# A change to a kernel

A Trainium2 kernel in raw Bass. Each change is traced through the code before it is run; then its result is given, and at the end why.

## The inputs

From the reference program:

~~~python
kernel_name = 'mk_xattn_ffn_d1_seqx_r8_f4d3d4'
~~~

The reference program's inputs, by name, type and shape:

~~~text
x: float32 [64, 64, 256]
ctx_512: float32 [64, 64, 64]
L0_xattn_Wq: float32 [2048, 256]
L0_xattn_w_kc_q: float32 [16, 128, 192]
L0_xattn_w_kc_kv: float32 [16, 128, 64]
L0_xattn_W_qr: float32 [16, 192, 64]
L0_xattn_W_kr: float32 [16, 64, 64]
L0_xattn_Wo: float32 [256, 2048]
L0_ffn_w1: float32 [1024, 256]
L0_ffn_w2: float32 [256, 1024]
~~~

## The kernel

This version passes the check below. Parts that the changes do not touch are left out, as marked.

~~~python
from contextlib import ExitStack
import numpy as np
import concourse.bass as bass
from concourse import mybir
F32 = mybir.dt.float32
F32R = mybir.dt.float32r
BF16 = mybir.dt.bfloat16
I32 = mybir.dt.int32
ALU = mybir.AluOpType
ACT = mybir.ActivationFunctionType
AX = mybir.AxisListType
P = 128
B, S, D = 64, 64, 256
L, DC = 64, 64
H, K = 16, 128
DCQ, R = 192, 64
F = 1024
HP = H // 2
KC = D // P
FC = F // P
NT = B * S // P
BB = 4
NB = B // BB
TB = BB * S
SLOTS = HP * 2
MAGIC = 1.5 * 2.0 ** 23
EPS_LN = 1e-5
EPS_Q = 1e-5
EPS_N = 1e-12
GT = 4
NG = NT // GT
GR = 4
GB = 4
QR = 8
QC = 16
CUBIC = 8.0 / 3.0
RSQRT_SCALE = -0.5 / CUBIC ** 3
RSQRT_OPS = 9
RSTD_STEPS = RSQRT_OPS + 3
KR = 8
YR = 4
GB = 4
LAST = NT + 7
NORM_STEPS = RSQRT_OPS + 4
def build(nc, x, kv, wq, wk_t, wqr, wkr_t, wkv, wo_t, w1_t, w2_t, consts, out):
    with ExitStack() as ctx:
        place = [(nc.sbuf_base + 63) // 64 * 64]
        def sb(name, shape, dt, at=None):
            size = int(np.prod(shape[1:])) * (2 if dt == BF16 else 4)
            where = place[0] if at is None else at[0]
            assert where + size <= nc.sbuf_top, name
            t = nc.alloc_sbuf_tensor_at(name, list(shape), dt, offset=where)
# ... lines 53 to 57 left out
        bh = sb("bh", [P, HP, D], F32R)
        bl = sb("bl", [P, HP, D], F32R)
        em = sb("em", [P, 2, P], F32R)
        ident = sb("ident", [P, P], F32)
        ones = sb("ones", [P, P], F32)
        w1q = sb("w1q", [P, KC, F], BF16)
        w2q = sb("w2q", [P, FC, D], BF16)
# ... lines 65 to 72 left out
        stat, amax, scl = [sb(n, [P, NB + 1, 4], F32) for n in ("stat", "amax", "scl")]
# ... lines 74 to 88 left out
        red = sb("red", [P, 2, P], F32, at)
# ... lines 90 to 94 left out
        ch = sb("ch", [P, 2, HP, P], F32R, at)
        cl = sb("cl", [P, 2, HP, P], F32R, at)
        cr = sb("cr", [P, HP, P], F32, at)
# ... lines 98 to 108 left out
        yo = sb("yo", [P, 2, D], F32, at)
# ... lines 110 to 113 left out
        qt = sb("qt", [P, 2, FC, P], BF16, at)
# ... lines 115 to 136 left out
        ps = [ctx.enter_context(nc.psum_tensor(f"ps{i}", [P, 512], F32)) for i in range(4)]
        hps = [ctx.enter_context(nc.psum_tensor(f"hps{i}", [P, 1024], F32)) for i in range(2)]
        bank = [ps[0][:, :], ps[1][:, :], ps[2][:, :], ps[3][:, :],
                hps[0][:, 0:512], hps[0][:, 512:1024], hps[1][:, 0:512], hps[1][:, 512:1024]]
        QB, CB, SB, T, O = bank[0:2], bank[2:4], bank[4:6], bank[6], bank[7]
        fw = [T[:, 3 * P + 4 * i:3 * P + 4 * i + 4] for i in range(3)]
        gm = [T[:, 3 * P + 16 + 2 * i:3 * P + 18 + 2 * i] for i in range(2)]
        rinv_d = nc.dram_tensor("rinv_d", [2, 2, 2, 512], F32, kind="Internal").ap()
        names = []
        names += """qr_loaded qr_last_loaded k_loaded k_last_loaded kr_loaded wq_loaded0 wq_loaded1 kv_loaded consts_loaded x_loaded0 x_loaded1
            x_loaded2 x_loaded3 wkv_loaded w1_loaded w2_loaded wo_loaded kv_swapped shift_rows0 shift_rows1 rinv_stored0 rinv_stored1
            rinv_spread xqt_turned0 xqt_turned1 gqt_turned0 gqt_turned1 out_stored0 out_stored1""".split()
        names += """const_set shift_zeroed t_made t_copied d_made d_copied at_made at_copied a_made a_hi a_lo_done rope_steps rope_done kvt_made
            kvt_copied_first bn_stats bn_means x_sums rstd_steps""".split()
        names += """b_made b_hi_done b_lo_done w_abs_sums w_totals w_mean_steps w_scaled w_clipped w_ternary""".split()
        names += """x_normed xt_made xt_hi xt_lo queries q_copied scores quad_maxima red_turned row_maxima shifted exp_done
            quad_sums rinv_steps contexts ctx_divided ctx_hi ctx_lo projected residuals x_centred x_squared x_maxima""".split()
        names += """x_scale_steps x_scaled x_rounded hidden gelu_done g_squared g_maxima
            g_scale_steps norm_steps g_scaled g_rounded products outputs kvt_turned kvt_copied""".split()
        sem = {n: ctx.enter_context(nc.semaphore(n)) for n in names}
        def at_least(e, s, value):
            if value > 0:
                e.wait_ge(s, value)
        def rsqrt(e, v, y, a, t, out, done, n):
            def step(ins, wait=True):
                nonlocal n
                n = n + 1
                ins.then_inc(done, 1)
                if wait:
                    e.wait_ge(done, n)
# ... lines 167 to 176 left out
        XPARTS = [0, 4, 16, 24, NT]
        XLOADS = [0, 4, 16, 24, NT]
# ... lines 179 to 189 left out
        def reciprocal_deviations(dve, part):
            c = slice(XPARTS[part], XPARTS[part + 1])
            w = XPARTS[part + 1] - XPARTS[part]
            v, t, r = [T[:, 3 * P + 32 + 16 * i:3 * P + 32 + 16 * i + w] if part else nw[2 + i][:, 0:w] for i in range(3)]
            y, a = nw[0][:, 0:w], nw[1][:, 0:w]
            n = part * RSTD_STEPS + 1
            at_least(dve, sem["rstd_steps"], n - 1)
            if part < 2:
                dve.wait_ge(sem["bn_means"], XPARTS[part + 1])
                dve.tensor_scalar(v, mv[:, c, 1], EPS_LN, None, ALU.add).then_inc(sem["rstd_steps"], 1)
            else:
                dve.wait_ge(sem["x_sums"], 2 * (XPARTS[part + 1] - XPARTS[2]))
                dve.tensor_scalar(v, mv[:, c, 1], 1.0 / D, EPS_LN, ALU.mult, ALU.add).then_inc(sem["rstd_steps"], 1)
            dve.wait_ge(sem["rstd_steps"], n)
            n = rsqrt(dve, v, y, a, t, r, sem["rstd_steps"], n)
            dve.tensor_scalar(rstd[:, c], r, RSQRT_SCALE, None, ALU.mult).then_inc(sem["rstd_steps"], 1)
            dve.wait_ge(sem["rstd_steps"], n + 1)
            dve.scalar_tensor_tensor(out=nmean[:, c], in0=mv[:, c, 0], scalar=-1.0 if part < 2 else 1.0, in1=rstd[:, c], op0=ALU.mult, op1=ALU.mult).then_inc(sem["rstd_steps"], 1)
# ... lines 208 to 211 left out
        def wide(t):
            return t.unsqueeze(1).to_broadcast([P, B // 2, t.shape[-1]])
# ... lines 214 to 217 left out
        def tile(t):
            return 0 <= t < NT
        def turns(n):
            return range(4 * ((n + 2) // 4), 4 * ((n + 2) // 4) + 4) if n % 4 == 2 and n + 2 < NT else ()
        FOLD = [CB[0], CB[1], O, O]
        USES = [("x", 0), ("q", 0, 0), ("q", 0, 1), ("x", 1), ("q", 0, 2), ("q", 0, 3)]
# ... lines 224 to 228 left out
                USES.append(("q", k, b))
            if n % 2 and k + 1 < NB:
                USES.append(("x", k + 1))
            if k < NB:
                USES.append(("q", k, b + 1))
            if turns(n):
                USES.append(("k", (n + 2) // 4))
            if n % 2 and tile(n - 5):
                USES += [("h", n - 5, 0), ("h", n - 5, 1)]
        def hscale(a, t):
            return a[:, t // 2, t % 2:t % 2 + 1]
        def gscale(a, t):
            return a[:, t // 2 + 1, 2 + t % 2:3 + t % 2]
        def turn_bank(*use):
            return QB[USES.index(use) % 2]
        def free_bank(pe, *use):
            n = USES.index(use)
            if n >= 2:
                kind, a, *b = USES[n - 2]
                if kind == "q":
                    pe.wait_ge(sem["q_copied"], 4 * a + b[0] + 1)
                if kind == "x":
                    pe.wait_ge(sem["xt_lo"], a + 1)
                if kind == "h":
                    pe.wait_ge(sem["gelu_done"], 2 * a + b[0] + 1)
                if kind == "k":
                    pe.wait_ge(sem["kvt_copied"], a)
        DB = [bank[4], bank[5], bank[0], bank[1]]
        AT = [bank[2], bank[3], bank[6], bank[7]]
        AB = [bank[4], bank[5], bank[2], bank[3]]
        def norm_x(pool, t):
            at_least(pool, sem["xt_made"], t // 2)
            if t in XPARTS[1:4]:
                pool.wait_ge(sem["rstd_steps"], (XPARTS.index(t) + 1) * RSTD_STEPS)
            pool.tensor_scalar(xn[:, t % 2, :], xs[:, t, :], rstd[:, t:t + 1], nmean[:, t:t + 1], ALU.mult, ALU.add).then_inc(sem["x_normed"], 1)
        def x_hi(act, k):
            act.wait_ge(sem["xt_made"], k + 1)
# ... lines 266 to 274 left out
        def x_lo(dve, k):
            dve.wait_ge(sem["xt_hi"], k + 1)
            dve.tensor_tensor(xl[:, k % 2, :, :].rearrange("p c t -> p (c t)"), turn_bank("x", k),
                              xh[:, k % 2, :, :].bitcast(F32).rearrange("p c t -> p (c t)"), ALU.subtract).then_inc(sem["xt_lo"], 1)
        with nc.Block() as block:
            @block.sync
            def _(sp):
                def shift_rows(u):
                    p = u % 2
                    sp.wait_ge(sem["row_maxima"], u + 1)
                    at_least(sp, sem["shifted"], 2 * (u - 1))
                    for gg in range(2):
                        sp.dma_start(shift[BB * gg:BB * gg + 2, p, :].bitcast(F32).rearrange("b (k s) -> b k s", s=32),
                                     nmax[:, p, 32 * gg:32 * gg + 32].bitcast(F32)).then_inc(sem[f"shift_rows{p}"], 16)
                def rinv_rows(u):
                    p = u % 2
                    sp.wait_ge(sem["rinv_steps"], 2 * u + 2)
                    at_least(sp, sem["rinv_spread"], 32 * (u - 1))
                    for b in range(2):
                        sp.dma_start(rinv_d[p, b, :, :].rearrange("g (k s) -> k g s", s=32),
                                     ri[64 + 16 * b:64 + 16 * b + 16, p, :].rearrange("k (g s) -> k g s", s=32)).then_inc(sem[f"rinv_stored{p}"], 16)
                def rinv_spread(u):
                    p = u % 2
                    sp.wait_ge(sem[f"rinv_stored{p}"], 32 * (u // 2 + 1))
                    at_least(sp, sem["ctx_divided"], 2 * u)
                    for half in range(2):
                        rows = rinv_d[p, :, :, :].rearrange("b g n -> (b g) n")[half:4 - half:3 - 2 * half, :]
                        sp.dma_start(rb[64 * half:64 * half + 64, :, :], rows.partition_broadcast(64)).then_inc(sem["rinv_spread"], 16)
                def turn_x(t):
                    sp.wait_ge(sem["x_rounded"], t + 1)
                    at_least(sp, sem["hidden"], 2 * (t - 1))
                    sp.dma_start_transpose(xqt[:, t % 2, :, :], xq[:, t % 2, :]).then_inc(sem[f"xqt_turned{t % 2}"], 16)
                def turn_g(t):
                    sp.wait_ge(sem["g_rounded"], t + 1)
                    at_least(sp, sem["products"], t - 1)
                    sp.dma_start_transpose(qt[:, t % 2, :, :], qb[:, t % 2, :]).then_inc(sem[f"gqt_turned{t % 2}"], 16)
                def store(t):
                    sp.wait_ge(sem["outputs"], t + 1)
                    sp.dma_start(out[:, t, :], yo[:, t % 2, :]).then_inc(sem[f"out_stored{t % 2}"], 16)
                sp.dma_start(wqr_a[:, :, :], wqr[0:P, :, :]).then_inc(sem["qr_loaded"], 16)
                sp.dma_start(wqr_b[0:R, :, :], wqr[P:DCQ, 0:HP, :]).then_inc(sem["qr_last_loaded"], 16)
                sp.dma_start(wk_b[0:R, :, :], wk_t[P:DCQ, 0:HP, :]).then_inc(sem["k_last_loaded"], 16)
                sp.dma_start(xs[:, 0:XLOADS[1], :], x[:, 0:XLOADS[1], :]).then_inc(sem["x_loaded0"], 16)
                sp.dma_start(wkr_s[0:R, :, :], wkr_t).then_inc(sem["kr_loaded"], 16)
                sp.dma_start(cst[:, 0:2 * DC + 2 * P], consts[:, 0:2 * DC + 2 * P]).then_inc(sem["consts_loaded"], 16)
                sp.dma_start(kv_s[:, :, :], kv).then_inc(sem["kv_loaded"], 16)
                sp.dma_start(id_c, consts[:, 2 * DC + 2 * BB * P:]).then_inc(sem["consts_loaded"], 16)
                sp.dma_start(wq_s[:, HP:H, :], wq[:, HP:H, :]).then_inc(sem["wq_loaded1"], 16)
                sp.dma_start(xs[:, XLOADS[1]:XLOADS[2], :], x[:, XLOADS[1]:XLOADS[2], :]).then_inc(sem["x_loaded1"], 16)
                sp.wait_ge(sem["t_made"], 1)
                sp.dma_start(wkv_s[:, :, :], wkv).then_inc(sem["wkv_loaded"], 16)
                sp.dma_start(wo_s[:, :, :], wo_t).then_inc(sem["wo_loaded"], 16)
                sp.wait_ge(sem["rope_done"], 1)
                sp.dma_start(kvs[0:DC, :, :], kvn[DC:P, 0:NT, :]).then_inc(sem["kv_swapped"], 16)
                sp.dma_start(kvs[DC:P, :, :], kvn[0:DC, 0:NT, :]).then_inc(sem["kv_swapped"], 16)
                sp.dma_start(xs[:, XLOADS[2]:XLOADS[3], :], x[:, XLOADS[2]:XLOADS[3], :]).then_inc(sem["x_loaded2"], 16)
                sp.dma_start(w1_s[:, :, :], w1_t.rearrange("(a p) n -> p a n", p=P)).then_inc(sem["w1_loaded"], 16)
                for n in range(LAST + 1):
                    if tile(n - 7):
                        turn_g(n - 7)
                    if tile(n):
                        shift_rows(n)
                    if tile(n - 1):
                        rinv_rows(n - 1)
                    if n % 2 and tile(n - 5):
                        turn_x(n - 5)
                        turn_x(n - 4)
                    if tile(n - 1):
                        rinv_spread(n - 1)
                    if n == 1:
                        sp.dma_start(w2_s[:, :, :], w2_t.rearrange("(a p) n -> p a n", p=P)).then_inc(sem["w2_loaded"], 16)
                    if n == 2:
                        sp.dma_start(xs[:, XLOADS[3]:XLOADS[4], :], x[:, XLOADS[3]:XLOADS[4], :]).then_inc(sem["x_loaded3"], 16)
                    if tile(n - 8):
                        store(n - 8)
                sp.wait_ge(sem["out_stored0"], 16 * (NT // 2))
                sp.wait_ge(sem["out_stored1"], 16 * (NT // 2))
            @block.gpsimd
            def _(pool):
                def ctx_lo(u, b):
                    pool.wait_ge(sem["ctx_hi"], 2 * u + b + 1)
                    at_least(pool, sem["projected"], u - 1)
                    pool.tensor_tensor(cl[:, u % 2, :, b * S:(b + 1) * S], cr[:, :, b * S:(b + 1) * S],
                                       ch[:, u % 2, :, b * S:(b + 1) * S].bitcast(F32), ALU.subtract).then_inc(sem["ctx_lo"], 1)
                def centre(t):
                    pool.wait_ge(sem["residuals"], t + 1)
                    at_least(pool, sem["x_squared"], t - YR + 1)
                    at_least(pool, sem["x_maxima"], t - YR + 1)
                    at_least(pool, sem["x_scaled"], t - YR + 1)
                    pool.tensor_scalar(yc[:, t % YR, :], xs[:, t, :], -float(D), xsum[:, t:t + 1], ALU.mult, ALU.add).then_inc(sem["x_centred"], 1)
                def x_round(t):
                    pool.wait_ge(sem["x_scale_steps"], 2 * (t // 2 + 1))
                    at_least(pool, sem["x_rounded"], t)
                    pool.tensor_scalar(xa[:, :], yc[:, t % YR, :], c1[:, t:t + 1], MAGIC, ALU.mult, ALU.add).then_inc(sem["x_scaled"], 1)
                    pool.wait_ge(sem["x_scaled"], t + 1)
                    at_least(pool, sem[f"xqt_turned{t % 2}"], 16 * (t // 2))
                    pool.tensor_scalar(xq[:, t % 2, :], xa[:, :], 1.0, -MAGIC, ALU.mult, ALU.add).then_inc(sem["x_rounded"], 1)
                def g_round(t):
                    if t == 0:
                        pool.wait_ge(sem["w_ternary"], 2)
                    pool.wait_ge(sem["g_scale_steps"], 2 * (t // 2 + 1))
                    at_least(pool, sem["g_rounded"], t)
                    pool.tensor_scalar(tq[:, :], g[:, t % GB, :], c2[:, t:t + 1], MAGIC, ALU.mult, ALU.add).then_inc(sem["g_scaled"], 1)
                    pool.wait_ge(sem["g_scaled"], t + 1)
                    at_least(pool, sem[f"gqt_turned{t % 2}"], 16 * (t // 2))
                    pool.tensor_scalar(qb[:, t % 2, :], tq[:, :], 1.0, -MAGIC, ALU.mult, ALU.add).then_inc(sem["g_rounded"], 1)
                def clip_weights(k):
                    pool.wait_ge(sem["w_mean_steps"], 4)
                    w = (w1_s, w2_s)[k]
                    pool.tensor_scalar(w[:, :, :], w[:, :, :], wscale[:, k:k + 1], MAGIC, ALU.mult, ALU.add).then_inc(sem["w_scaled"], 1)
                    pool.wait_ge(sem["w_scaled"], k + 1)
                    pool.tensor_scalar(w[:, :, :], w[:, :, :], MAGIC + 1.0, MAGIC - 1.0, ALU.min, ALU.max).then_inc(sem["w_clipped"], 1)
                pool.memset(ones[:, :], 1.0).then_inc(sem["const_set"], 1)
                pool.memset(shift[:, :, :].bitcast(F32), 0.0).then_inc(sem["shift_zeroed"], 1)
                pool.memset(red[:, :, :], 1.0).then_inc(sem["const_set"], 2)
                pool.wait_ge(sem["rstd_steps"], RSTD_STEPS)
                for t in range(2):
                    norm_x(pool, t)
                for t in range(2, 4):
                    norm_x(pool, t)
                for n in range(LAST):
                    if tile(n - 7):
                        g_round(n - 7)
                    if n % 2 and tile(n - 5):
                        x_round(n - 5)
                        x_round(n - 4)
                    if tile(n - 2):
                        ctx_lo(n - 2, 0)
                        ctx_lo(n - 2, 1)
                    if tile(n - 3):
                        centre(n - 3)
                    if n % 2 == 0 and tile(n + 4):
                        norm_x(pool, n + 4)
                        norm_x(pool, n + 5)
                    if n in (3, 4):
                        clip_weights(n - 3)
            @block.scalar
            def _(act):
                def q_out(k, b):
                    act.wait_ge(sem["queries"], 4 * k + b + 1)
                    at_least(act, sem["scores"], 2 * (k - 1))
                    act.activation(qf[:, k % 2, 2 * b:2 * b + 2, :], turn_bank("q", k, b).rearrange("p (h t) -> p h t", t=TB), ACT.Copy).then_inc(sem["q_copied"], 1)
                def kvt_out(m):
                    act.wait_ge(sem["kvt_turned"], m)
                    at_least(act, sem["scores"], 4 * m - 3)
                    act.activation(kvt[:, 4 * m % KR:4 * m % KR + 4, :], turn_bank("k", m).rearrange("p (i c) -> p i c", c=P), ACT.Copy).then_inc(sem["kvt_copied"], 1)
                def exp(u, b):
                    act.wait_ge(sem["shifted"], 2 * u + b + 1)
                    at_least(act, sem["contexts"], u - 1)
                    at_least(act, sem["quad_sums"], 2 * u + b - 3)
                    act.activation(pe32[:, u % 2, b, :], SB[b], ACT.Exp).then_inc(sem["exp_done"], 1)
                def ctx_hi(u, b):
                    act.wait_ge(sem["ctx_divided"], 2 * u + b + 1)
                    at_least(act, sem["projected"], u - 1)
                    act.activation(ch[:, u % 2, :, b * S:(b + 1) * S], cr[:, :, b * S:(b + 1) * S], ACT.Copy).then_inc(sem["ctx_hi"], 1)
                def square_x(t):
                    act.wait_ge(sem["x_centred"], t + 1)
                    at_least(act, sem["x_squared"], t)
                    act.activation(sqx[:, :], yc[:, t % YR, :], ACT.Square, scale=float(D) ** -0.5, accum_out=hscale(stat, t)).then_inc(sem["x_squared"], 1)
                def gelu(t, half):
                    act.wait_ge(sem["hidden"], 2 * t + half + 1)
                    if t in (1, 3) and half == 0:
                        act.wait_ge(sem["w_ternary"], (t + 1) // 2)
                    if half == 0:
                        act.wait_ge(sem["norm_steps"], NORM_STEPS * (t // 2 + 1))
                        at_least(act, sem["g_scaled"], t - GB + 1)
                        at_least(act, sem["g_maxima"], t - GB + 1)
                        at_least(act, sem["g_squared"], t - GB + 1)
                    act.activation(g[:, t % GB, 512 * half:512 * half + 512], turn_bank("h", t, half), ACT.Gelu, scale=hscale(scl, t)).then_inc(sem["gelu_done"], 1)
                def square_g(t):
                    act.wait_ge(sem["gelu_done"], 2 * t + 2)
                    at_least(act, sem["g_squared"], t)
                    act.activation(sqj[:, :], g[:, t % GB, :], ACT.Square, scale=float(F) ** -0.5, accum_out=gscale(stat, t)).then_inc(sem["g_squared"], 1)
# ... lines 448 to 530 left out
                    if n in (4, 6):
                        ternary(n // 6)
                    if n % 2 == 0 and 7 <= n < 15:
                        sums(17 + n, 18 + n)
                    if n % 2 == 0 and tile(n - 5):
                        square_g(n - 5)
                    if n % 2 and tile(n - 5):
                        gelu(n - 5, 0)
                        gelu(n - 5, 1)
            @block.tensor
            def _(pe):
                def kv_t(m):
                    free_bank(pe, "k", m)
                    for i in range(4):
                        ins = pe.transpose(turn_bank("k", m)[:, i * P:(i + 1) * P], kvn[:, 4 * m + i:4 * m + i + 2, :].rearrange("p j d -> p (j d)"), ident[:, :])
                    ins.then_inc(sem["kvt_turned"], 1)
                def queries(k, b):
                    if k == 0 and b % 2 == 0:
                        pe.wait_ge(sem["a_lo_done"], b + 2)
# ... lines 550 to 559 left out
                    m.then_inc(sem["queries"], 1)
                def scores(u):
                    k = u // 2
                    if u % 2 == 0:
                        pe.wait_ge(sem["q_copied"], 4 * k + 4)
                    if u == 0:
                        pe.wait_ge(sem["kvt_copied_first"], 2)
                    if u >= 3:
                        at_least(pe, sem["kvt_copied"], u // 4)
                    at_least(pe, sem["exp_done"], 2 * u)
                    for b in range(2):
                        cols = slice((u % 2) * P + b * S, (u % 2) * P + (b + 1) * S)
                        for gg in range(2):
                            src, dst = slice(64 * gg, 64 * gg + 64), slice(64 * (gg ^ b), 64 * (gg ^ b) + 64)
                            m = pe.matmul(SB[b][dst, :], kvt[src, (u - gg) % KR, b * L:(b + 1) * L], qf[src, k % 2, :, cols], start=True, stop=False, skip_group_check=True)
                    m.then_inc(sem["scores"], 1)
                def turned(u):
                    if u < NT:
                        pe.wait_ge(sem["quad_maxima"], 2 * u + 2)
                    if u >= 1:
                        pe.wait_ge(sem["quad_sums"], 2 * u)
                    at_least(pe, sem["row_maxima"], u)
                    at_least(pe, sem["rinv_steps"], 2 * (u - 2) + 1)
                    if u == 3:
                        pe.wait_ge(sem["w_abs_sums"], 2)
                        pe.matmul(T[:, 2 * P:2 * P + 2], ones[:, :], wabs[:, :], start=True, stop=True).then_inc(sem["w_totals"], 1)
                    if u == 4:
                        pe.wait_ge(sem["w_mean_steps"], 3)
                    pe.transpose(T[:, 0:P], red[:, u % 2, :], ident[:, :]).then_inc(sem["red_turned"], 1)
                def shifts(u):
                    if u == 0:
                        pe.wait_ge(sem["shift_zeroed"], 1)
                    pe.wait_ge(sem[f"shift_rows{u % 2}"], 32 * (u // 2 + 1))
                    for b in range(2):
                        pe.matmul(SB[b], em[:, b, :], shift[:, u % 2, :], start=False, stop=True, skip_group_check=True).then_inc(sem["shifted"], 1)
                def contexts(u):
                    pe.wait_ge(sem["exp_done"], 2 * u + 2)
                    at_least(pe, sem["ctx_divided"], 2 * u)
                    for b in range(2):
                        for gg in range(2):
                            src, dst = slice(64 * (gg ^ b), 64 * (gg ^ b) + 64), slice(64 * gg, 64 * gg + 64)
                            m = pe.matmul(CB[b][dst, :], (kvn, kvs)[gg][src, u, :], pe32[src, u % 2, b, :], start=True, stop=True, skip_group_check=True)
                    m.then_inc(sem["contexts"], 1)
                def project(u, half):
                    if half == 0:
                        pe.wait_ge(sem["ctx_lo"], 2 * u + 2)
                        at_least(pe, sem["outputs"], u - 4)
                        at_least(pe, sem["residuals"], u)
                    for hp in range(half * HP // 2, (half + 1) * HP // 2):
                        c_h, c_l = ch[:, u % 2, hp, :], cl[:, u % 2, hp, :]
                        pe.matmul(O[:, 0:D], c_h, bh[:, hp, :], start=(hp == 0), stop=False)
                        pe.matmul(O[:, 0:D], c_h, bl[:, hp, :], start=False, stop=False)
                        m = pe.matmul(O[:, 0:D], c_l, bh[:, hp, :], start=False, stop=(hp == HP - 1))
                    if half == 1:
                        m.then_inc(sem["projected"], 1)
                def fold_out(q):
                    if q == 3:
# ... lines 617 to 622 left out
                    m.then_inc(sem["b_made"], 1)
                def up(t, half):
                    pe.wait_ge(sem[f"xqt_turned{t % 2}"], 16 * (t // 2 + 1))
                    if t == 0 and half == 0:
                        pe.wait_ge(sem["w_ternary"], 1)
                    free_bank(pe, "h", t, half)
                    for c in range(KC):
                        m = pe.matmul(turn_bank("h", t, half), xqt[:, t % 2, c, :], w1q[:, c, 512 * half:512 * half + 512], start=(c == 0), stop=(c == KC - 1))
                    m.then_inc(sem["hidden"], 1)
                def down(t):
                    pe.wait_ge(sem[f"gqt_turned{t % 2}"], 16 * (t // 2 + 1))
                    pe.wait_ge(sem["residuals"], min(t + 5, NT))
                    if t == 0:
                        pe.wait_ge(sem["w_ternary"], 2)
                    at_least(pe, sem["outputs"], t)
                    for c in range(FC):
                        m = pe.matmul(O[:, D:2 * D], qt[:, t % 2, c, :], w2q[:, c, :], start=(c == 0), stop=(c == FC - 1))
                    m.then_inc(sem["products"], 1)
                pe.wait_ge(sem["qr_loaded"], 16)
                pe.wait_ge(sem["k_loaded"], 16)
                pe.wait_ge(sem["qr_last_loaded"], 32)
                pe.wait_ge(sem["k_last_loaded"], 32)
                for j in range(4):
                    for r in range(2):
                        for c in range(2):
                            h = HP * r + 2 * j + c
# ... lines 649 to 734 left out
                        if n == 1:
                            pe.wait_ge(sem["b_lo_done"], 2)
                            pe.wait_ge(sem["kv_swapped"], 32)
                        contexts(n - 1)
                    if tile(n - 7):
                        down(n - 7)
                    if n % 2 and tile(n - 5):
                        up(n - 5, 0)
                        up(n - 5, 1)
            @block.vector
            def _(dve):
                def quadrant_max(u, b):
                    if b == 0:
                        dve.wait_ge(sem["scores"], u + 1)
                        if u == 0:
                            dve.wait_ge(sem["const_set"], 5)
                    dve.tensor_reduce(red[:, u % 2, 16 * b:16 * b + 16], SB[b].rearrange("p (k s) -> p k s", s=32), AX.X, ALU.max,
                                      apply_transpose=True).then_inc(sem["quad_maxima"], 1)
                def quadrant_sum(u, b):
                    dve.wait_ge(sem["exp_done"], 2 * u + b + 1)
                    if b == 0:
                        at_least(dve, sem["red_turned"], u)
                    dve.tensor_reduce(red[:, (u + 1) % 2, 64 + 16 * b:80 + 16 * b], pe32[:, u % 2, b, :].rearrange("p (k s) -> p k s", s=32),
                                      AX.X, ALU.add, apply_transpose=True).then_inc(sem["quad_sums"], 1)
                def row_max(u):
                    dve.wait_ge(sem["red_turned"], u + 1)
                    at_least(dve, sem[f"shift_rows{u % 2}"], 32 * (u // 2))
                    dve.tensor_reduce(nmax[:, u % 2, :].rearrange("p (g s) -> p g s", s=32),
                                      T[0:32, 0:P].rearrange("p (g a s) -> p g s a", g=2, a=2), AX.X, ALU.max, negate=True).then_inc(sem["row_maxima"], 1)
                def row_sum(u):
                    hi = slice(64, 96)
                    dve.wait_ge(sem["red_turned"], u + 2)
                    dve.tensor_reduce(rs[hi, u % 2, :].rearrange("p (g s) -> p g s", s=32),
                                      T[hi, 0:P].rearrange("p (g a s) -> p g s a", g=2, a=2), AX.X, ALU.add).then_inc(sem["rinv_steps"], 1)
                    dve.wait_ge(sem["rinv_steps"], 2 * u + 1)
                    at_least(dve, sem[f"rinv_stored{u % 2}"], 32 * (u // 2))
                    dve.reciprocal(ri[hi, u % 2, :], rs[hi, u % 2, :]).then_inc(sem["rinv_steps"], 1)
                def divide(u, b):
                    if b == 0:
                        dve.wait_ge(sem["contexts"], u + 1)
                        dve.wait_ge(sem["rinv_spread"], 32 * (u + 1))
                        at_least(dve, sem["ctx_lo"], 2 * u)
                    dve.tensor_tensor(cr[:, :, b * S:(b + 1) * S], CB[b].rearrange("p (h s) -> p h s", s=S),
                                      rb[:, b, :].rearrange("p (h s) -> p h s", s=S), ALU.mult).then_inc(sem["ctx_divided"], 1)
                def residual(t):
                    dve.wait_ge(sem["projected"], t + 1)
                    dve.scalar_tensor_tensor(out=xs[:, t, :], in0=O[:, 0:D], scalar=1.0, in1=xs[:, t, :], op0=ALU.mult, op1=ALU.add,
                                             accum_out=xsum[:, t:t + 1]).then_inc(sem["residuals"], 1)
                def x_max(t):
                    dve.wait_ge(sem["x_centred"], t + 1)
                    dve.tensor_reduce(hscale(amax, t), yc[:, t % YR, :], AX.X, ALU.max, apply_absolute_value=True).then_inc(sem["x_maxima"], 1)
                def x_scale(p):
                    c = slice(2 * p, 2 * p + 2)
                    dve.wait_ge(sem["x_maxima"], 2 * p + 2)
                    dve.tensor_scalar(gm[0], amax[:, p, 0:2], FLOOR1, -1.0 / 127.0, ALU.max, ALU.mult).then_inc(sem["x_scale_steps"], 1)
                    dve.wait_ge(sem["x_scale_steps"], 2 * p + 1)
                    dve.reciprocal(c1[:, c], gm[0]).then_inc(sem["x_scale_steps"], 1)
                def g_max(t):
                    dve.wait_ge(sem["gelu_done"], 2 * t + 2)
                    dve.tensor_reduce(gscale(amax, t), g[:, t % GB, :], AX.X, ALU.max, apply_absolute_value=True).then_inc(sem["g_maxima"], 1)
                def g_scale(p):
                    c = slice(2 * p, 2 * p + 2)
                    dve.wait_ge(sem["g_maxima"], 2 * p + 2)
                    dve.tensor_scalar(gm[1], amax[:, p + 1, 2:4], FLOOR2, 1.0 / 127.0, ALU.max, ALU.mult).then_inc(sem["g_scale_steps"], 1)
                    dve.wait_ge(sem["g_scale_steps"], 2 * p + 1)
                    dve.reciprocal(c2[:, c], gm[1]).then_inc(sem["g_scale_steps"], 1)
                def norms(j):
                    c = slice(2 if j >= NB else 0, 2 if j < 1 else 4)
                    v, y, a, t, r, m, s = fw[0][:, c], rw[0][:, c], rw[1][:, c], fw[1][:, c], fw[2][:, c], amax[:, j, c], scl[:, j, c]
                    done, n = sem["norm_steps"], NORM_STEPS * j
                    if j < NB:
                        dve.wait_ge(sem["x_squared"], 2 * j + 2)
                        dve.wait_ge(sem["x_maxima"], 2 * j + 2)
                    if j >= 1:
                        dve.wait_ge(sem["g_squared"], 2 * j)
                        dve.wait_ge(sem["g_maxima"], 2 * j)
                    at_least(dve, done, n)
                    dve.tensor_scalar(fw[0][:, 0:2], stat[:, min(j, NB - 1), 0:2], LEAST1, None, ALU.max).then_inc(done, 1)
                    dve.tensor_scalar(fw[0][:, 2:4], stat[:, j, 2:4] if j else stat[:, 0, 0:2], LEAST2, None, ALU.max).then_inc(done, 1)
                    dve.wait_ge(done, n + 2)
                    rsqrt(dve, v, y, a, t, r, done, n + 2)
                    dve.scalar_tensor_tensor(out=t, in0=r, scalar=RSQRT_SCALE, in1=m, op0=ALU.mult, op1=ALU.mult).then_inc(done, 1)
                    dve.wait_ge(done, n + NORM_STEPS - 1)
                    dve.scalar_tensor_tensor(out=s, in0=t, scalar=EPS_Q, in1=wfactor[:, c], op0=ALU.max, op1=ALU.mult).then_inc(done, 1)
                def finish(t):
                    dve.wait_ge(sem["products"], t + 1)
                    dve.wait_ge(sem["norm_steps"], NORM_STEPS * (t // 2 + 2))
                    at_least(dve, sem[f"out_stored{t % 2}"], 16 * (t // 2))
                    dve.scalar_tensor_tensor(out=yo[:, t % 2, :], in0=O[:, D:2 * D], scalar=gscale(scl, t),
                                             in1=xs[:, t, :], op0=ALU.mult, op1=ALU.add).then_inc(sem["outputs"], 1)
                def w_means():
                    dve.wait_ge(sem["w_totals"], 1)
                    total = T[:, 2 * P:2 * P + 2]
                    dve.tensor_scalar(wmean[:, 0:2], total, 1.0 / (F * D), EPS_Q, ALU.mult, ALU.max).then_inc(sem["w_mean_steps"], 1)
                    for k in range(2):
                        dve.tensor_scalar(wfactor[:, 2 * k:2 * k + 2], total[:, k:k + 1].to_broadcast([P, 2]), 1.0 / (F * D * 127.0), EPS_Q / 127.0,
                                          ALU.mult, ALU.max).then_inc(sem["w_mean_steps"], 1)
                    dve.wait_ge(sem["w_mean_steps"], 1)
                    dve.reciprocal(wscale[:, :], wmean[:, 0:2]).then_inc(sem["w_mean_steps"], 1)
                    dve.wait_ge(sem["w_mean_steps"], 4)
                def b_lo(q):
                    dve.wait_ge(sem["b_hi_done"], q + 1)
                    dve.tensor_tensor(bl[:, 2 * q:2 * q + 2, :].rearrange("p h d -> p (h d)"), FOLD[q],
                                      bh[:, 2 * q:2 * q + 2, :].bitcast(F32).rearrange("p h d -> p (h d)"), ALU.subtract).then_inc(sem["b_lo_done"], 1)
                def a_lo(q):
                    dve.wait_ge(sem["a_hi"], q + 1)
                    o = slice((q // 2) * 512, (q // 2 + 1) * 512)
                    dve.tensor_tensor(al[:, q % 2, o], AB[q], ah[:, q % 2, o].bitcast(F32), ALU.subtract).then_inc(sem["a_lo_done"], 1)
                statistics(dve, 0, XPARTS[1])
                reciprocal_deviations(dve, 0)
                dve.wait_ge(sem["kv_loaded"], 16)
                dve.wait_ge(sem["consts_loaded"], 32)
                dve.tensor_copy(ident[:, :], id_c).then_inc(sem["const_set"], 1)
                dve.tensor_copy(em[:, :, :], em_c.rearrange("p (b c) -> p b c", c=P)).then_inc(sem["const_set"], 1)
                dve.tensor_tensor(kvn[:, 0:NT, :], kv_s[:, :, :], wide(cos_t), ALU.mult).then_inc(sem["rope_steps"], 1)
# ... lines 850 to 864 left out
                for n in range(LAST):
# ... lines 866 to 889 left out
                        g_max(n - 6)
                        g_max(n - 5)
                        g_scale((n - 6) // 2)
                        if n in (6, 18):
                            reciprocal_deviations(dve, 2 + n // 18)
                        if tile(n - 7):
                            finish(n - 7)
                    if n == 0:
                        reciprocal_deviations(dve, 1)
                    if tile(n):
                        quadrant_sum(n, 0)
                        quadrant_sum(n, 1)
                    if tile(n - 7) and (n % 2 or not tile(n - 6)):
                        finish(n - 7)
                    if n == 0:
                        b_lo(0)
                    if n < 3:
                        b_lo(n + 1)
def _constants():
    inv = (1.0 / np.float32(10000.0) ** (np.arange(0, DC, 2, dtype=np.float32) / np.float32(DC))).astype(np.float32)
    a = np.arange(L, dtype=np.float32)[:, None] * inv[None, :]
    sin, cos = np.repeat(np.sin(a), 2, axis=-1), np.repeat(np.cos(a), 2, axis=-1)
    sin[:, :DC // 2] *= -1
    c = np.zeros((P, 2 * DC + 2 * BB * P + P), np.float32)
    c[:, 0:DC], c[:, DC:2 * DC] = np.tile(cos, (2, 1)), np.tile(sin, (2, 1))
    for b in range(BB):
        for gg in range(2):
            at = 2 * DC + b * P + gg * 64
            c[BB * gg + b, at:at + 64] = 1
            at += BB * P
            c[BB * gg + b, at:at + 64] = 1
            c[2 * BB + BB * gg + b, at:at + 64] = 1
    c[:, 2 * DC + 2 * BB * P:] = np.eye(P, dtype=np.float32)
    return c
def kernel(x, ctx_512, L0_xattn_Wq, L0_xattn_w_kc_q, L0_xattn_w_kc_kv, L0_xattn_W_qr, L0_xattn_W_kr, L0_xattn_Wo, L0_ffn_w1, L0_ffn_w2):
    import concourse.bacc as _bacc
    from concourse.bass_utils import run_bass_kernel_spmd as _run
    def lay(a, shape, axes):
        return np.ascontiguousarray(np.asarray(a).reshape(shape).transpose(axes))
# ... lines 929 to 942 left out
    aps = {n: nc.dram_tensor(n, a.shape, mybir.dt.from_np(a.dtype), kind="ExternalInput").ap() for n, a in ins.items()}
    aps["out"] = nc.dram_tensor("out", (P, NT, D), F32, kind="ExternalOutput").ap()
# ... lines 945 to 949 left out
~~~

## The check

Each version is built for the chip and then run in the instruction-level simulator with its race detector on. The run must end, and the outputs must be finite and agree with the reference within bounds. A version can fail by a data race, a semaphore race, a deadlock, NaN or inf, wrong values, a read of memory that it has not written, or a refusal by the build. The simulator fills memory that was never written with NaN and refuses most reads of bytes that still belong to an earlier tile.

## Change 1, to the kernel above

~~~diff
--- before.py
+++ after.py
@@ -40,7 +40,7 @@
 KR = 8
 YR = 4
 GB = 4
-LAST = NT + 7
+LAST = NT - 1
 NORM_STEPS = RSQRT_OPS + 4
 def build(nc, x, kv, wq, wk_t, wqr, wkr_t, wkv, wo_t, w1_t, w2_t, consts, out):
     with ExitStack() as ctx:
@@ -151,7 +151,7 @@
         names += """b_made b_hi_done b_lo_done w_abs_sums w_totals w_mean_steps w_scaled w_clipped w_ternary""".split()
         names += """x_normed xt_made xt_hi xt_lo queries q_copied scores quad_maxima red_turned row_maxima shifted exp_done
             quad_sums rinv_steps contexts ctx_divided ctx_hi ctx_lo projected residuals x_centred x_squared x_maxima""".split()
-        names += """x_scale_steps x_scaled x_rounded hidden gelu_done g_squared g_maxima
+        names += """x_scale_steps x_scaled x_rounded hidden gelu_done g_squared g_maxima ctx_lo_last sums_turned
             g_scale_steps norm_steps g_scaled g_rounded products outputs kvt_turned kvt_copied""".split()
         sem = {n: ctx.enter_context(nc.semaphore(n)) for n in names}
         def at_least(e, s, value):
@@ -235,6 +235,8 @@
                 USES.append(("k", (n + 2) // 4))
             if n % 2 and tile(n - 5):
                 USES += [("h", n - 5, 0), ("h", n - 5, 1)]
+        for t in range(LAST - 5, NT):
+            USES += [("h", t, 0), ("h", t, 1)]
         def hscale(a, t):
             return a[:, t // 2, t % 2:t % 2 + 1]
         def gscale(a, t):
@@ -329,11 +331,10 @@
                 sp.dma_start(kvs[DC:P, :, :], kvn[0:DC, 0:NT, :]).then_inc(sem["kv_swapped"], 16)
                 sp.dma_start(xs[:, XLOADS[2]:XLOADS[3], :], x[:, XLOADS[2]:XLOADS[3], :]).then_inc(sem["x_loaded2"], 16)
                 sp.dma_start(w1_s[:, :, :], w1_t.rearrange("(a p) n -> p a n", p=P)).then_inc(sem["w1_loaded"], 16)
-                for n in range(LAST + 1):
+                for n in range(LAST):
                     if tile(n - 7):
                         turn_g(n - 7)
-                    if tile(n):
-                        shift_rows(n)
+                    shift_rows(n)
                     if tile(n - 1):
                         rinv_rows(n - 1)
                     if n % 2 and tile(n - 5):
@@ -347,6 +348,34 @@
                         sp.dma_start(xs[:, XLOADS[3]:XLOADS[4], :], x[:, XLOADS[3]:XLOADS[4], :]).then_inc(sem["x_loaded3"], 16)
                     if tile(n - 8):
                         store(n - 8)
+                store(LAST - 8)
+                shift_rows(LAST)
+                turn_g(LAST - 7)
+                rinv_rows(LAST - 1)
+                turn_x(LAST - 5)
+                turn_x(LAST - 4)
+                rinv_spread(LAST - 1)
+                rinv_rows(LAST)
+                store(LAST - 7)
+                turn_g(LAST - 6)
+                rinv_spread(LAST)
+                store(LAST - 6)
+                turn_x(LAST - 3)
+                turn_x(LAST - 2)
+                turn_g(LAST - 5)
+                turn_g(LAST - 4)
+                store(LAST - 5)
+                turn_x(LAST - 1)
+                turn_x(LAST)
+                turn_g(LAST - 3)
+                store(LAST - 4)
+                turn_g(LAST - 2)
+                store(LAST - 3)
+                turn_g(LAST - 1)
+                store(LAST - 2)
+                turn_g(LAST)
+                store(LAST - 1)
+                store(LAST)
                 sp.wait_ge(sem["out_stored0"], 16 * (NT // 2))
                 sp.wait_ge(sem["out_stored1"], 16 * (NT // 2))
             @block.gpsimd
@@ -408,6 +437,29 @@
                         norm_x(pool, n + 5)
                     if n in (3, 4):
                         clip_weights(n - 3)
+                g_round(LAST - 7)
+                x_round(LAST - 5)
+                x_round(LAST - 4)
+                centre(LAST - 3)
+                ctx_lo(LAST - 2, 0)
+                ctx_lo(LAST - 2, 1)
+                g_round(LAST - 6)
+                centre(LAST - 2)
+                ctx_lo(LAST - 1, 0)
+                ctx_lo(LAST - 1, 1)
+                x_round(LAST - 3)
+                x_round(LAST - 2)
+                ctx_lo(LAST, 0)
+                g_round(LAST - 5)
+                centre(LAST - 1)
+                g_round(LAST - 4)
+                centre(LAST)
+                x_round(LAST - 1)
+                x_round(LAST)
+                g_round(LAST - 3)
+                g_round(LAST - 2)
+                g_round(LAST - 1)
+                g_round(LAST)
             @block.scalar
             def _(act):
                 def q_out(k, b):
@@ -537,6 +589,37 @@
                     if n % 2 and tile(n - 5):
                         gelu(n - 5, 0)
                         gelu(n - 5, 1)
+                square_x(LAST - 4)
+                ctx_hi(LAST - 2, 0)
+                ctx_hi(LAST - 2, 1)
+                exp(LAST, 0)
+                exp(LAST, 1)
+                square_x(LAST - 3)
+                gelu(LAST - 5, 0)
+                gelu(LAST - 5, 1)
+                gelu(LAST - 4, 0)
+                gelu(LAST - 4, 1)
+                ctx_hi(LAST - 1, 0)
+                ctx_hi(LAST - 1, 1)
+                square_x(LAST - 2)
+                square_g(LAST - 5)
+                ctx_hi(LAST, 0)
+                ctx_hi(LAST, 1)
+                square_g(LAST - 4)
+                gelu(LAST - 3, 0)
+                gelu(LAST - 3, 1)
+                gelu(LAST - 2, 0)
+                gelu(LAST - 2, 1)
+                square_x(LAST - 1)
+                square_x(LAST)
+                square_g(LAST - 3)
+                square_g(LAST - 2)
+                gelu(LAST - 1, 0)
+                gelu(LAST - 1, 1)
+                gelu(LAST, 0)
+                gelu(LAST, 1)
+                square_g(LAST - 1)
+                square_g(LAST)
             @block.tensor
             def _(pe):
                 def kv_t(m):
@@ -586,6 +669,29 @@
                     if u == 4:
                         pe.wait_ge(sem["w_mean_steps"], 3)
                     pe.transpose(T[:, 0:P], red[:, u % 2, :], ident[:, :]).then_inc(sem["red_turned"], 1)
+                def turned_maxima(u):
+                    pe.wait_ge(sem["quad_maxima"], 2 * u + 2)
+                    pe.wait_ge(sem["row_maxima"], u)
+                    pe.wait_ge(sem["rinv_steps"], 2 * (u - 2) + 1)
+                    pe.transpose(T[0:64, 0:P], red[:, u % 2, 0:64], ident[:, :]).then_inc(sem["red_turned"], 1)
+                def turned_sums(u):
+                    pe.wait_ge(sem["quad_sums"], 2 * u + 2)
+                    pe.wait_ge(sem["row_maxima"], NT)
+                    pe.wait_ge(sem["rinv_steps"], 2 * (u - 1) + 1)
+                    pe.transpose(T[:, 0:P], red[:, (u + 1) % 2, :], ident[:, :]).then_inc(sem["sums_turned"], 1)
+                def project_last():
+                    u = LAST
+                    pe.wait_ge(sem["ctx_hi"], 2 * u + 2)
+                    pe.wait_ge(sem["outputs"], u - 4)
+                    pe.wait_ge(sem["residuals"], u)
+                    for hp in range(HP):
+                        pe.matmul(O[:, 0:D], ch[:, u % 2, hp, :], bh[:, hp, :], start=(hp == 0), stop=False)
+                        pe.matmul(O[:, 0:D], ch[:, u % 2, hp, :], bl[:, hp, :], start=False, stop=False)
+                    pe.wait_ge(sem["ctx_lo"], 2 * u + 1)
+                    pe.wait_ge(sem["ctx_lo_last"], 1)
+                    for hp in range(HP):
+                        m = pe.matmul(O[:, 0:D], cl[:, u % 2, hp, :], bh[:, hp, :], start=False, stop=(hp == HP - 1))
+                    m.then_inc(sem["projected"], 1)
                 def shifts(u):
                     if u == 0:
                         pe.wait_ge(sem["shift_zeroed"], 1)
@@ -741,6 +847,40 @@
                     if n % 2 and tile(n - 5):
                         up(n - 5, 0)
                         up(n - 5, 1)
+                scores(LAST)
+                project(LAST - 3, 0)
+                turned_maxima(LAST)
+                project(LAST - 3, 1)
+                turned_sums(LAST - 1)
+                down(LAST - 7)
+                shifts(LAST)
+                contexts(LAST - 1)
+                up(LAST - 5, 0)
+                up(LAST - 5, 1)
+                up(LAST - 4, 0)
+                turned_sums(LAST)
+                up(LAST - 4, 1)
+                project(LAST - 2, 0)
+                project(LAST - 2, 1)
+                contexts(LAST)
+                down(LAST - 6)
+                project(LAST - 1, 0)
+                project(LAST - 1, 1)
+                up(LAST - 3, 0)
+                up(LAST - 3, 1)
+                up(LAST - 2, 0)
+                up(LAST - 2, 1)
+                down(LAST - 5)
+                project_last()
+                down(LAST - 4)
+                up(LAST - 1, 0)
+                up(LAST - 1, 1)
+                up(LAST, 0)
+                up(LAST, 1)
+                down(LAST - 3)
+                down(LAST - 2)
+                down(LAST - 1)
+                down(LAST)
             @block.vector
             def _(dve):
                 def quadrant_max(u, b):
@@ -763,7 +903,10 @@
                                       T[0:32, 0:P].rearrange("p (g a s) -> p g s a", g=2, a=2), AX.X, ALU.max, negate=True).then_inc(sem["row_maxima"], 1)
                 def row_sum(u):
                     hi = slice(64, 96)
-                    dve.wait_ge(sem["red_turned"], u + 2)
+                    if u + 1 < LAST:
+                        dve.wait_ge(sem["red_turned"], u + 2)
+                    else:
+                        dve.wait_ge(sem["sums_turned"], u + 2 - LAST)
                     dve.tensor_reduce(rs[hi, u % 2, :].rearrange("p (g s) -> p g s", s=32),
                                       T[hi, 0:P].rearrange("p (g a s) -> p g s a", g=2, a=2), AX.X, ALU.add).then_inc(sem["rinv_steps"], 1)
                     dve.wait_ge(sem["rinv_steps"], 2 * u + 1)
@@ -776,6 +919,12 @@
                         at_least(dve, sem["ctx_lo"], 2 * u)
                     dve.tensor_tensor(cr[:, :, b * S:(b + 1) * S], CB[b].rearrange("p (h s) -> p h s", s=S),
                                       rb[:, b, :].rearrange("p (h s) -> p h s", s=S), ALU.mult).then_inc(sem["ctx_divided"], 1)
+                def context_low():
+                    u, b = LAST, 1
+                    dve.wait_ge(sem["ctx_hi"], 2 * u + b + 1)
+                    dve.wait_ge(sem["projected"], u - 1)
+                    dve.tensor_tensor(cl[:, u % 2, :, b * S:(b + 1) * S], cr[:, :, b * S:(b + 1) * S],
+                                      ch[:, u % 2, :, b * S:(b + 1) * S].bitcast(F32), ALU.subtract).then_inc(sem["ctx_lo_last"], 1)
                 def residual(t):
                     dve.wait_ge(sem["projected"], t + 1)
                     dve.scalar_tensor_tensor(out=xs[:, t, :], in0=O[:, 0:D], scalar=1.0, in1=xs[:, t, :], op0=ALU.mult, op1=ALU.add,
@@ -896,15 +1045,64 @@
                             finish(n - 7)
                     if n == 0:
                         reciprocal_deviations(dve, 1)
-                    if tile(n):
+                    if n < LAST - 1:
                         quadrant_sum(n, 0)
                         quadrant_sum(n, 1)
-                    if tile(n - 7) and (n % 2 or not tile(n - 6)):
+                    if n % 2 and tile(n - 7):
                         finish(n - 7)
                     if n == 0:
                         b_lo(0)
                     if n < 3:
                         b_lo(n + 1)
+                quadrant_max(LAST, 0)
+                quadrant_max(LAST, 1)
+                quadrant_sum(LAST - 1, 0)
+                row_max(LAST)
+                x_max(LAST - 4)
+                x_scale(NB - 3)
+                quadrant_sum(LAST - 1, 1)
+                divide(LAST - 2, 0)
+                divide(LAST - 2, 1)
+                row_sum(LAST - 1)
+                residual(LAST - 3)
+                x_max(LAST - 3)
+                norms(NB - 3)
+                finish(LAST - 7)
+                quadrant_sum(LAST, 0)
+                quadrant_sum(LAST, 1)
+                row_sum(LAST)
+                divide(LAST - 1, 0)
+                divide(LAST - 1, 1)
+                residual(LAST - 2)
+                x_max(LAST - 2)
+                x_scale(NB - 2)
+                g_max(LAST - 5)
+                divide(LAST, 0)
+                divide(LAST, 1)
+                context_low()
+                g_max(LAST - 4)
+                g_scale(NB - 3)
+                residual(LAST - 1)
+                finish(LAST - 6)
+                norms(NB - 2)
+                x_max(LAST - 1)
+                residual(LAST)
+                x_max(LAST)
+                x_scale(NB - 1)
+                finish(LAST - 5)
+                g_max(LAST - 3)
+                g_max(LAST - 2)
+                g_scale(NB - 2)
+                norms(NB - 1)
+                finish(LAST - 4)
+                finish(LAST - 3)
+                g_max(LAST - 1)
+                g_max(LAST)
+                g_scale(NB - 1)
+                finish(LAST - 2)
+                norms(NB)
+                finish(LAST - 1)
+                finish(LAST)
 def _constants():
     inv = (1.0 / np.float32(10000.0) ** (np.arange(0, DC, 2, dtype=np.float32) / np.float32(DC))).astype(np.float32)
     a = np.arange(L, dtype=np.float32)[:, None] * inv[None, :]
~~~

### Trace

1. The hunks, in order. P=128, NT=32, NB=16.
- `LAST` goes from 39 to 31, so the PE, ACT, Pool and DVE loops shown end at n=30.
- Semaphores `ctx_lo_last` and `sums_turned` are added.
- `USES` gains ("h", 26..31), which alternate over QB.
- SP: the loop covers n=0..30, then an explicit tail of shift, rinv, turn and store.
- Pool: tail of g_round, x_round, centre and ctx_lo, with ctx_lo(31,0) only.
- ACT: tail of square_x, ctx_hi, exp, gelu and square_g.
- PE helpers: `turned_maxima` (T[0:64]), `turned_sums` (T, `sums_turned`) and `project_last` (O[:,0:D]).
- PE: the tail calls.
- DVE: `row_sum` switches its semaphore, `context_low` writes cl slot 1, quadrant_sum in the loop stops at n=29, and a tail follows.

2. Do the loops and tails together cover every tile once? Pool's loop ends with g_round(23), centre(27), ctx_lo(28,·). Its tail starts g_round(24), centre(28), ctx_lo(29,0). DVE's printed loop part ends with finish(23), g_max(24), g_max(25) and g_scale(12) at n=30. Its tail starts with finish(24) and g_max(26). quadrant_sum ends at 29 and resumes at 30. The heads of the PE, ACT and DVE loops are partly left out, but the tail starts fit the visible offsets. SP stores 0..22 in the loop and 23..31 in the tail, 16 per parity, which meets the final waits. Closed as far as printed.

3. Do the split transposes misread `red` or T? turned_maxima(31) waits `quad_maxima` 64, `row_maxima` 31 and `rinv_steps` 59. It reads red slot 1, columns 0:64, and writes T[0:64]. quadrant_sum(30) writes slot 1, columns 64:96, so the two are disjoint; its `red_turned` >= 30 means turned(29) has finished with those columns. turned_sums(30) waits `quad_sums` 62, `row_maxima` 32 and `rinv_steps` 59, so row_max(31) and the T read in row_sum(29) are over. turned_sums(31) waits `quad_sums` 64 and `rinv_steps` 61, which is the T read in row_sum(30). row_sum(30) and row_sum(31) wait `sums_turned` 1 and 2. The transpose operands are [128,64] in, [64,128] out, with a 128-wide identity: legal, and PSUM is the output. Closed.

4. Do the reciprocal rows keep their slots? rinv_rows(31) waits `rinv_steps` 64 and `rinv_spread` 960, which is 30 spreads, so the reader of rinv_d slot 1 (spread 29) is done. rinv_spread(31) waits `rinv_stored1` 512 and `ctx_divided` 62, so `rb` is free after divide(30). divide(31) waits 1024. Spread 31 cannot start until divide(30) has seen 992, so the counts do not mix. Closed.

5. Is the DVE half of cl covered? Pool writes cl[:,1,:,0:64] and raises `ctx_lo` to 63. `context_low` waits `ctx_hi` 64 and `projected` 30, writes columns 64:128 and raises `ctx_lo_last`. project_last waits `ctx_lo` 63 and `ctx_lo_last` 1 before it reads cl. Both earlier cl readers in that slot, project(29), are behind `projected` 30. Every byte has a writer before the read. Closed.

6. Do the norms and gelu chains advance? gelu(26) needs norms(13), which needs square_x(27) and g_squared 26: ACT's tail puts square_x(27) first. gelu(28) needs norms(14), which needs `x_squared` 30 and `g_squared` 28: square_x(29), square_g(26) and square_g(27) precede gelu(28) on ACT. gelu(30) needs norms(15), with square_x(31) and square_g(29) ahead of it. finish(26) and finish(27) need 15 norms calls, that is, norms(14); this stands ahead of both on DVE. No cycle among these alone.

7. Bank O is shared: residual reads O[:,0:D] and finish reads O[:,D:2D] on DVE, while PE writes either half. The Trainium skill's PSUM page says two engines on one bank and quadrant collide even at disjoint columns. The waits must therefore keep PE out until DVE has emptied both halves.
- project(28): `outputs` >= 24, downs issued 0..23. Covered.
- down(24): `residuals` >= 29. Covered.
- project(29): `outputs` >= 25, then down(25) with `residuals` >= 30.
- project(30): `outputs` >= 26, then down(26) with `residuals` >= 31.
- project_last: `outputs` >= u - 4 = 27, then down(27) with `residuals` >= 32.
The exclusion holds. No down is placed inside an open project group, so start flags do not clear a live sum either.

8. Can each of those waits be met by DVE in its own order? One increment of `outputs` comes from each finish. After the loop finish(0..23) gives 24. The tail has finish(24) after norms(13), giving 25, needed by project(29). `residual(LAST - 2)` follows it, so project(29) can run. Next on DVE: x_max(29), x_scale(14), g_max(26), divide(31), context_low, g_max(27), g_scale(13), `residual(LAST - 1)`, `finish(LAST - 6)`.

9. project(30) needs `outputs` 26, and this is finish(25), since LAST - 6 = 25. On DVE, `residual(LAST - 1)` comes first and waits `projected` >= 31, the increment of project(30). PE's project(30,0) calls `at_least(pe, sem["outputs"], u - 4)` with 30 - 4 = 26. Is 26 already there before residual(30)? The finishes so far are 0..24, which is 25. So PE waits for finish(25), and DVE, in order, sits in residual(30) ahead of finish(25). That is a cycle.

10. Is the count off by one? Check against project(29): value 25, finish(24) = `finish(LAST - 7)` does precede residual(29). For the loop, project(u) needs u-4, e.g. project(27) needs 23, finish(22), run at n=29; residual(27) comes at n=30. So the formula is consistent, and the tail order for u=30 is one finish short. A second cycle of the same shape follows: project_last needs 27, finish(26), while `residual(LAST)` stands before `finish(LAST - 5)`.

11. Could another engine raise `outputs`? Only finish does: `.then_inc(sem["outputs"], 1)`. down(25) is issued on PE before project(30), so its product exists, but nobody reads it: DVE is held in residual(30). The DVE queue is strict FIFO by the skill's PSUM page. ACT, Pool and SP then stall behind `residuals`, `norm_steps` and `outputs`.

12. Weighing. The transposes, spreads, cl split and bank exclusion are ordered by printed waits, and nothing printed fails in the build or earlier in the run. The cycle of PE `outputs` >= 26 against DVE `projected` >= 31 does not depend on timing, and every schedule reaches it. The forecast is that the run stops in the tail with PE and DVE waiting on each other.

Verdict before the run: it deadlocks (chance of passing: 3 in 100).

### Result

The version deadlocked.

~~~text
DeadlockException: Deadlock detected!
simulate(): machine quiescent with 6 timeline(s) still parked — deadlock:
  Core 0: DVE waits for PE, PE waits for DVE.
  Core 0: DVE is stuck at I-7738 (TensorScalarPtr, kernel.py:930): projected (Sem175) is 30 and must be >= 31. PE I-5933 (Matmult, kernel.py:718) would add 1, but comes 24 instructions after I-5909, where PE is stuck; 1 more instruction would add to it.
  Core 0: PE is stuck at I-5909 (EventSemaphore, just before kernel.py:716): outputs (Sem194) is 25 and must be >= 26. DVE I-7742 (TensorScalarPtr, kernel.py:972) would add 1, but comes 2 instructions after I-7738, where DVE is stuck; 6 more instructions would add to it.
  Core 0: PL is stuck at I-1524 (EventSemaphore, just before kernel.py:393): residuals (Sem176) is 30 and must be >= 31. DVE I-7738 (TensorScalarPtr, kernel.py:930) would add 1, but DVE is stuck at it; 1 more instruction would add to it.
  Core 0: ACT is stuck at I-2780 (EventSemaphore, just before kernel.py:495): hidden (Sem183) is 56 and must be >= 57. PE I-5937 (Matmult, kernel.py:736) would add 1, but comes 27 instructions after I-5909, where PE is stuck; 7 more instructions would add to it.
  Core 0: SP is stuck at I-738 (DMACopy, kernel.py:315): outputs (Sem194) is 25 and must be >= 26. DVE I-7742 (TensorScalarPtr, kernel.py:972) would add 1, but comes 2 instructions after I-7738, where DVE is stuck; 6 more instructions would add to it.
~~~

## Trying a fix

Steps 9 and 10 found this fault: DVE is parked in residual(30) with `projected` 30 of 31, PE before project(30) with `outputs` 25 of 26. Both `finish(LAST - 6)` and, in the second cycle, `finish(LAST - 5)` must precede the residuals whose projects wait for them.

~~~diff
--- before.py
+++ after.py
@@ -1083,12 +1083,12 @@
                 g_max(LAST - 4)
                 g_scale(NB - 3)
+                finish(LAST - 6)
                 residual(LAST - 1)
-                finish(LAST - 6)
                 norms(NB - 2)
                 x_max(LAST - 1)
+                finish(LAST - 5)
                 residual(LAST)
                 x_max(LAST)
                 x_scale(NB - 1)
-                finish(LAST - 5)
                 g_max(LAST - 3)
                 g_max(LAST - 2)
~~~

finish(25) needs down(25), which PE issues before project(30), and norms(13). finish(26) needs down(26), before project_last; its `residuals` 31 and norms(14) come earlier on DVE. Later waits also close: up(29) needs gelu(28) and norms(14), down(28) needs finish(27). The O bank exclusion is kept. The risk is a race or value fault that the deadlock hid in the last tiles, or a left-out line; this seems small. Chance of passing: 90 in 100.

The patched version passed the check.

The pass confirms that both cycles are gone; the patched version was not run on a chip. The patch cures the fault: two calls move on DVE, and no wait or count changes. It adds no order between those finishes and residuals that the printed waits do not already force, since project(30) and `project_last` wait for the same finishes. The try's "must precede" holds for these waits as they stand. The second swap was not tested alone, nor was its cycle ever run.

## Why change 1 failed

The rule comes from the code's waits: project(u) waits for `outputs` u - 4, so finish(u - 5) has to stand before residual(u) on DVE. The DVE loop ends each iteration with finish(n - 7) already issued, so finish(n - 8) lies one iteration back; likely residual(n - 3) is in the left-out lines, which gives exactly that order. The hand-written tail lost this distance. The Trainium skill's PSUM page adds that the VectorE queue is strict FIFO, so a chip would hang too (not run).

The trace in hindsight. The forecast of a deadlock was right, and steps 8 and 9 decided it. Step 11 is false on ACT in "ACT, Pool and SP then stall behind `residuals`, `norm_steps` and `outputs`": ACT is parked on `hidden`, because up(28, 0) comes after project(30) on PE. Pool on `residuals` and SP on `outputs` are right. Step 10's "residual(27) comes at n=30" rests on left-out lines. Its second cycle recounts correctly but was never run. The failing run left the `project_last` part of step 5 and the bank exclusion of step 7 unsettled beyond the stop; the patched version keeps those waits, ran to the end and passed with the race detector on.

To carry over. When a loop's end is unrolled into hand-ordered tails per engine, count each semaphore up to every wait and check that the increment it needs does not stand, on the other engine, behind a wait for something that this engine does only after its own wait, be it directly or through further engines. A wait for something that this engine has already issued ahead of its own wait does not by itself close a cycle. Here each project's `outputs` value had to be matched with the finishes placed before the same tile's residual.
